# A change to a kernel

A Trainium2 kernel in raw Bass. Each change is traced through the code before it is run; then its result is given, and at the end why.

## The inputs

From the reference program:

~~~python
kernel_name = 'mk_adj_resnorm_d4_adj_64_10cda7'
~~~

The reference program's inputs, by name, type and shape:

~~~text
x: float32 [4096, 64]
adj: float32 [4096, 4096]
L0_gnn_weight: float32 [4, 64, 64]
L1_gnn_W_gat: float32 [64, 64]
L1_gnn_a_gat: float32 [128, 1]
L1_gnn_w_ih_e: float32 [192, 128]
L1_gnn_w_hh_e: float32 [192, 64]
L1_gnn_b_ih_e: float32 [192]
L1_gnn_b_hh_e: float32 [192]
L1_gnn_w_ih_n: float32 [192, 64]
L1_gnn_w_hh_n: float32 [192, 64]
L1_gnn_b_ih_n: float32 [192]
L1_gnn_b_hh_n: float32 [192]
L2_gnn_weight: float32 [64, 64]
L2_gnn_bias: float32 [64]
L3_gnn_weight: float32 [64, 64]
L3_gnn_bias: float32 [64]
~~~

## The kernel

This version passes the check below. Parts that the changes do not touch are left out, as marked.

~~~python
from contextlib import ExitStack
import numpy as np
import concourse.bass as bass
from concourse import mybir
ALU = mybir.AluOpType
ACT = mybir.ActivationFunctionType
AX_X = mybir.AxisListType.X
F32 = mybir.dt.float32
BF16 = mybir.dt.bfloat16
I16 = mybir.dt.int16
U8 = mybir.dt.uint8
P = 128
N = 4096
F = 64
NB = N // P
QC = 1024
NQ = N // QC
GB = 4
NS = NB // GB
HALF = 512
CB = QC // P
RING = 4
SLOTS = NQ * NS
# ... lines 24 to 38 left out
def adjacency_stack(nc, adjT, x, xT, cheb_w, gatWT, gat_a2, wieT, wheT, bie, bhe, winT, whnT, bin_, bhn,
                    w2, b2, w3, b3, out):
    adj_slots = adjT.rearrange("(g k p) (q c) -> p g k q c", k=GB, p=P, c=QC)
    codes_dram = nc.dram_tensor("codes", [SLOTS, 2, P, GB * HALF], U8, kind="Internal").ap()
    ctx = ExitStack()
    with ctx:
# ... lines 45 to 48 left out
        ps = ctx.enter_context(nc.psum_tensor("ps", [P, 8, HALF], F32))
        WORK = 26 * 1024
        ring = sb("ring", [P, RING, GB, QC])
        X = sb("X", [P, NB, F])
        Y = sb("Y", [P, NB, F])
        room_f = sb("room_f", [P, CB, F])
        stage_words = sb("stage_words", [P, 2 * GB * P])
        turn_in = sb("turn_in", [P, QC])
        diag = sb("diag", [P, NB])
        degrees = sb("degrees", [P, NB, 2])
        edge_sum = sb("edge_sum", [P, NB])
        stats = sb("stats", [P, 10, NB])
# ... lines 61 to 85 left out
        fold = sb("fold", [P, F])
        at = [0]
        def carve(words, reset=None):
            if reset is not None:
                at[0] = reset
            a = at[0]
            at[0] += words
            assert at[0] <= WORK, at[0]
            return work[:, a:a + words]
        T1 = carve(NB * F, 0).rearrange("p (b f) -> p b f", f=F)
        T2_words = carve(NB * F)
# ... lines 97 to 99 left out
        sets = [carve(2 * GB * QC // 2) for _ in range(2)]
        present, signs = (w.bitcast(BF16).rearrange("p (t k c) -> p t k c", t=2, k=GB) for w in sets)
        mask, later = (w[:, 0:GB * HALF].bitcast(BF16).rearrange("p (t k c) -> p t k c", t=2, k=GB) for w in sets)
        xT_parts = [w[0:F, GB * HALF:2 * GB * HALF] for w in sets]
        codes = carve(2 * GB * HALF // 4).bitcast(U8).rearrange("p (t k c) -> p t k c", t=2, k=GB)
        row_sum = carve(NQ * QC).rearrange("p (q c) -> p q c", c=QC)
        count_in = carve(QC)
        spare = work[:, WORK - 2 * GB * QC:WORK].rearrange("p (r k c) -> p r k c", r=2, k=GB)
        assert at[0] <= WORK - 2 * GB * QC
        more_words = carve(2 * 2 * QC // 2, 0)
        less_words = carve(2 * 2 * QC // 2)
        negs_words = carve(2 * 2 * QC)
        more, less = (w.bitcast(BF16).rearrange("p (t k c) -> p t k c", t=2, k=2) for w in (more_words, less_words))
        negs = negs_words.rearrange("p (t k c) -> p t k c", t=2, k=2)
        parts2 = carve(NB * 3 * F // 2).bitcast(BF16).rearrange("p (b n) -> p b n", n=3 * F)
        hid = carve(CB * 8 * F).rearrange("p (c g n) -> p c g n", c=CB, g=2)
        parts = carve(NB * 3 * F // 2).bitcast(BF16).rearrange("p (b n) -> p b n", n=3 * F)
        weighted_in = carve(QC)
        hT = carve(QC)[0:F + 1, :]
        h2T = carve(HALF)
        own = carve(GB * P).rearrange("p (k c) -> p k c", k=GB)
        shares = carve(CB * P).rearrange("p (c n f) -> p c n f", c=CB, n=2)
        small = carve(16 * 2 * CB).rearrange("p (i c n) -> p i c n", i=16, c=CB)
        gate_words = carve(CB * 2 * F)
# ... lines 124 to 132 left out
        fold_hi = carve(4 * HALF, 0).rearrange("p (i c) -> p i c", c=HALF)
        aggT = carve(N // 2)
        angles = carve(3 * QC).rearrange("p (u c) -> p u c", u=3)
        fold_odd = carve(8 * HALF).rearrange("p (i c) -> p i c", c=HALF)
        assert at[0] == 11 * QC
        U = carve(NB * U_COLS).rearrange("p (b f) -> p b f", f=U_COLS)
        U_E, U_POS, U_NEG, U_B, U_A = range(F, F + 5)
        dist_region = carve(N)
        UT = dist_region[0:ROWS, :]
        signs_w = dist_region[MOVE:MOVE + 3, 0:N // 2].bitcast(BF16)
        signs_m = dist_region[MOVE:MOVE + 3, N // 2:N].bitcast(BF16)
        VT = carve(N)[0:ROWS, :]
        logs = [stage_words[:], carve(QC), turn_in[:]]
        kc, kx = stats[:, 4, :], stats[:, 6, :]
        fold_lo = Y[:].rearrange("p b f -> p (b f)").rearrange("p (i c) -> p i c", c=HALF)
        folded = [(fold_odd[:, 0:4, :], fold_odd[:, 4:8, :]), (fold_lo, fold_hi)]
        x_moved = carve(NB * F).rearrange("p (b f) -> p b f", f=F)
        points = ring[:, 1, 2:4, :].rearrange("p k c -> p (k c)").rearrange("p (b f) -> p b f", f=F)
        rooms = [fold_odd[:, 4 * i:4 * i + 4, :].rearrange("p i c -> p (i c)").rearrange("p (b f) -> p b f", f=F)
                 for i in range(2)]
        def strip(quad):
            return ring[:, 2 + quad % 2].rearrange("p k (t c) -> p (k t) c", c=HALF)
        def strip_part(quad, t):
            return ring[:, 2 + quad % 2].rearrange("p k (i t c) -> p t (k i) c", i=2, t=2)[:, t]
        def own_blocks(slot, s):
            first = slot[:, 0, s * GB * P:(s * GB + 1) * P]
            return bass.AP(first.tensor, first.offset, [first.ap[0], (QC + P, GB), (1, P)])
# ... lines 160 to 172 left out
        units, off_units, own_units = [], [], []
        for five in range(UNITS // 5):
            for kind in "OODOD" if five < UNITS // 5 - 1 else "OOODD":
                left, stream = (off_left, off_units) if kind == "O" else (own_left, own_units)
                u = Unit(len(units), *left.pop(0))
                u.place = len(stream)
                stream.append(u)
                units.append(u)
# ... lines 181 to 184 left out
        ends = [u for u in units if u.last]
        for stream in (off_units, own_units):
            done = 0
            for u in stream:
                u.kept_before = done
                if u.last:
                    done = ends.index(u) + 1
        for u in units:
            u.sums = 4 if u.off else 5
            u.edges = ring[:, 0, u.place % 4, :] if u.off else ring[:, 1, u.place % 2, :]
        for u in off_units:
            u.offs = u.place
            u.quad = u.place // GB
            u.cols = slice(u.place % GB * P, (u.place % GB + 1) * P)
# ... lines 199 to 206 stand in the diff
        n = 0
        for quad, end in enumerate(quad_ends):
            n = max(n, end + 3, MOVED_AT[-1] + 2)
# ... lines 210 to 216 stand in the diff
            products_end.append(n - 1)
        def unit_at(n):
            return units[n] if 0 <= n < UNITS else None
        def off_at(n):
            u = unit_at(n)
            return u if u and u.off else None
        PAIRS = 2 * NS
        L2_TILES = [(Q, s) for part in ((0, 1, 2, 3), (4, 5), (6, 7)) for Q in (0, 1) for s in part]
        L2_TILES += [(Q, s) for Q in (2, 3) for s in range(NS)]
# ... lines 226 to 232 stand in the diff
        def dve_decays(i):
            return max(i - ACT_ONLY, 0)
        block = ctx.enter_context(nc.Block())
        loaded = [sem(f"loaded{r}") for r in range(RING)]
        consts_in = sem("consts_in")
# ... lines 238 to 305 left out
        sum2_copied = sem("sum2_copied")
        sum2_turned = sem("sum2_turned")
        sum2_read = sem("sum2_read")
# ... lines 309 to 317 left out
        dist_ready = sem("dist_ready")
        raised = sem("raised")
# ... lines 320 to 360 left out
        class Tile:
            def __init__(self, t):
                self.t = t
                self.p, rest = divmod(t, SLOTS)
# ... lines 365 to 373 left out
                self.ranked = self.t if self.p == 0 else self.t - SLOTS if self.p == 2 else None
# ... lines 375 to 377 left out
        tiles = [Tile(t) for t in range(3 * SLOTS)]
# ... lines 379 to 381 left out
        for a in tiles:
            want = (a.q, a.g)
            if a.t % SLOTS == 0:
# ... lines 385 to 392 left out
            else:
                a.slot = held.index(want)
# ... lines 395 to 397 left out
            a.room = ring[:, a.slot] if a.slot < RING else spare[:, a.slot - RING]
# ... lines 399 to 406 left out
        def _(sp):
            def wait_for_last_use(t):
                sp.wait_ge(tile_multiplied, t + 1)
                sp.wait_ge(tile_masked, t + 1)
                if t >= SLOTS:
                    sp.wait_ge(tile_signed, min(t + 1 - SLOTS, SLOTS))
            for a in tiles:
# ... lines 414 to 417 left out
                sp.dma_start(a.room, adj_slots[:, a.g:a.g + 1, :, a.q:a.q + 1, :].rearrange(
# ... lines 419 to 431 left out
            for u in range(2):
                sp.wait_ge(codes_stored[u], SLOTS * 16)
            sp.wait_ge(pair_used, 2 + 2 * SLOTS)
            for i, (Q, s) in enumerate(L2_TILES):
# ... lines 436 to 441 left out
                src = codes_dram[Q * NS + s:Q * NS + s + 1].rearrange("a h p n -> p (a h) n")
# ... lines 443 to 453 left out
            def load_strip(quad):
                J, I = units[quad_ends[quad]].J, units[quad_ends[quad]].I
                for t in range(2):
                    first = t * HALF + quad % 2 * 2 * P
                    src = adj_slots[:, I * 2:(I + 1) * 2, :, J:J + 1, first:first + 2 * P].rearrange(
                        "p g k b c -> p (g k) (b c)")
                    sp.dma_start(strip_part(quad, t), src).then_inc(strip_in[quad % 2], 16)
            sp.wait_ge(pair_used, 2 + 2 * (SLOTS - RING + 2))
# ... lines 462 to 465 left out
            for r in (2, 3):
                sp.wait_ge(pair_used, 2 + 2 * (SLOTS - RING + r + 1))
                load_strip(r - 2)
            turns = [(own_units[i - 2].n + 1, 0, i) for i in range(2, len(own_units))]
            turns += [(off_units[i - 3].n + 1, 1, i) for i in range(4, len(off_units), 2)]
            turns += [(quad_ends[q - 2] + 1, 2, q) for q in range(2, len(quad_ends))]
            for done, kind, i in sorted(turns):
# ... lines 473 to 482 left out
        def _(pool):
# ... lines 484 to 497 left out
            step(nc.gpsimd.memset(fold[:], 0.0))
            diagonal(fold[:], 0, 1.0, F)
            diagonal(fold[:], -F, 1.0, F)
# ... lines 501 to 517 left out
            for i in range(SLOTS):
# ... lines 519 to 523 left out
            def copy_last_signs(h):
                cols = slice(3 * QC + h * HALF, 3 * QC + (h + 1) * HALF)
                pool.wait_ge(ut_copied, 4 + h)
                nc.gpsimd.tensor_scalar(signs_w[:, cols], UT[F:F + 3, cols], -FAR / DIST_SCALE, None,
                                        ALU.mult).then_inc(last_signs_copied, 1)
                pool.wait_ge(vt_tail_copied, 4 + h)
                pool.wait_ge(last_signs_copied, 2 * h + 1)
                nc.gpsimd.tensor_copy(signs_m[:, cols], VT[F:F + 3, cols]).then_inc(last_signs_copied, 1)
                pool.wait_ge(last_signs_copied, 2 * h + 2)
            for u in units:
                pool.wait_ge(g_made, u.n + 1)
                if u.off:
                    pool.wait_ge(edges_in[0][u.place // 2 % 2], (u.place // 4 + 1) * 16)
# ... lines 537 to 545 stand in the diff
                if n == 0:
                    pe.wait_ge(weights_made, 1)
                if n >= 2:
                    pe.wait_ge(first_read, n - 1)
                pe.wait_ge(xT_in[n // 2], 16)
                for c in range(8):
                    b = n * 8 + c
                    part = xT_parts[n // 2][:, b % (NB // 2) * P:(b % (NB // 2) + 1) * P]
# ... lines 554 to 573 left out
            def count(a):
                u = a.t % 2
                pe.wait_ge(tile_masked, a.t + 1)
                pe.wait_ge(tile_signed, a.t - SLOTS + 1)
                if a.own:
                    pe.wait_ge(diag_masked, 2 * (2 * (a.turn - NQ) + a.g % 2 + 1))
                if a.s == 0:
                    if a.turn == NQ:
                        pe.wait_ge(codes_made, 2 * SLOTS)
                    else:
                        pe.wait_ge(counts_copied, a.turn - NQ)
                for k in (0, 2):
                    st, sp_ = a.s == 0 and k == 0, a.s == NS - 1 and k == 2
                    for h in range(2):
                        cols = slice(h * HALF, (h + 1) * HALF)
# ... lines 589 to 593 left out
            def turn(n):
                last = tiles[n * NS]
                pe.wait_ge(product_copied, 2 * (n + 1))
                for c in range(CB):
                    mm = nc.tensor.matmul(ps[:, last.banks + c // 4, (c % 4) * P:(c % 4 + 1) * P],
                                          turn_in[:, c * P:(c + 1) * P], turn_w[:, last.p, :], start=True, stop=True)
# ... lines 600 to 612 left out
            for a in tiles:
# ... lines 614 to 623 left out
                for pair in range(2):
                    for h in range(2):
                        start, stop = a.s == 0 and pair == 0, a.s == NS - 1 and pair == 1
                        cols = slice(h * HALF, (h + 1) * HALF)
                        for i in range(2):
                            k = 2 * pair + i
                            mm = nc.tensor.matmul(ps[i * F:(i + 1) * F, a.banks + h, :], rows_of(a, k),
                                                  a.room[:, k, cols], start=start, stop=stop)
# ... lines 632 to 634 left out
                if a.t == 2 * SLOTS:
# ... lines 636 to 646 left out
            pe.wait_ge(row_added, 4 * SLOTS)
            pe.wait_ge(codes_made, 4 * SLOTS)
            for b in range(NB):
# ... lines 650 to 663 left out
            def score(n):
# ... lines 665 to 668 left out
                for c in range(CB):
                    mm = nc.tensor.matmul(ps[:, 5, 2 * c:2 * c + 2], turn_in[:, c * P:(c + 1) * P], w_score[:],
# ... lines 671 to 679 left out
            def hidden(n, blocks):
                pe.wait_ge(sums_weighted, n + 1)
                pe.wait_ge(scores_read, n + 1)
                for c in blocks:
# ... lines 684 to 688 left out
                    nc.tensor.matmul(ps[:, bank, 0:3 * F], turn_in[:, cols], w_edge[:], start=False, stop=True,
# ... lines 690 to 692 left out
            def turn_rows(n):
# ... lines 694 to 696 left out
                for j in range(CB // 2):
                    two = Y[:, n * CB + 2 * j:n * CB + 2 * j + 2, :].rearrange("p c f -> p (c f)")
# ... lines 699 to 706 left out
            for q in range(NQ):
                for m in range(PAIRS):
# ... lines 709 to 727 left out
                    for i in range(2):
# ... lines 729 to 732 left out
                        for h in range(2):
                            cols = slice(h * HALF, (h + 1) * HALF)
# ... lines 735 to 747 left out
            def decayed(i):
                Q, s = L2_TILES[i]
                pe.wait_ge(part_made[1][2], s // 2 + 1)
                pe.wait_ge(decay_act, i + 1)
                pe.wait_ge(decay_pool, i + 1)
                if dve_decays(i + 1):
                    pe.wait_ge(decay_dve, dve_decays(i + 1))
                if s == 0 and Q < 2:
                    for copied in sums_copied:
                        pe.wait_ge(copied, 2 * NQ)
                if s == 0 and Q == 2:
                    pe.wait_ge(hid_read, NB)
                    pe.wait_ge(support_read, NQ)
                for k in range(GB):
                    for h in range(2):
                        w = decay[i % 2][:, k, h * HALF:(h + 1) * HALF].bitcast(BF16)
                        nc.tensor.matmul(ps[:, 2 * Q + h, :], parts2[:, s * GB + k, 0:2 * F], w,
                                         start=s == 0 and k == 0, stop=False)
                for k in (0, 2):
                    for h in range(2):
                        for t in range(2):
                            w = decay[i % 2][:, k + t, h * HALF:(h + 1) * HALF].bitcast(BF16)
                            mm = nc.tensor.matmul(ps[t * F:(t + 1) * F, 2 * Q + h, :],
                                                  parts2[:, s * GB + k + t, 2 * F:3 * F], w,
                                                  start=False, stop=s == NS - 1 and k == 2)
                mm.then_inc(decay_used, 1)
# ... lines 774 to 780 stand in the diff
                pe.wait_ge(ext_ready, n + 1)
                for c in range(CB):
                    mm = nc.tensor.transpose(ps[:, 2 * n + c // 4, (c % 4) * P:(c % 4 + 1) * P], U[:, n * CB + c, :],
                                             ident[:])
                mm.then_inc(uv_ready, 1)
# ... lines 786 to 789 left out
            def turn_last_nodes(h):
                if h == 0:
                    pe.wait_ge(ext_ready, NQ)
                    pe.wait_ge(moved_kept, NQ - 1)
                else:
                    wait_for_copies(4)
                for c in range(GB):
                    mm = nc.tensor.transpose(ps[:, 7, c * P:(c + 1) * P], U[:, 3 * CB + h * GB + c, :], ident[:])
                mm.then_inc(uv_ready, 1)
            turn_h(3)
            score(3)
            decayed(0)
            spread_shares(3)
            turn_rows(2)
            decayed(1)
            hidden(3, range(4))
            supports(2)
            hidden(3, range(4, CB))
            for i in range(2, 12):
# ... lines 809 to 820 stand in the diff
                if u.n >= 2:
                    pe.wait_ge(sum_made, u.n - 1)
                for h in range(2):
                    cols = slice(u.I * QC + h * HALF, u.I * QC + (h + 1) * HALF)
                    mm = nc.tensor.matmul(ps[:, u.banks + h, :], UT[:, u.rows * P:(u.rows + 1) * P], VT[:, cols],
                                          start=True, stop=True)
                mm.then_inc(dist_ready, 1)
            def push_apart(u):
# ... lines 829 to 833 left out
                for h in range(2):
                    cols = slice(u.I * QC + h * HALF, u.I * QC + (h + 1) * HALF)
                    mm = nc.tensor.matmul(ps[:, u.banks + h, :], signs_w[:, u.rows * P:(u.rows + 1) * P],
                                          signs_m[:, cols], start=False, stop=True, skip_group_check=True)
                mm.then_inc(far_added, 1)
            def move_x(n):
# ... lines 840 to 846 stand in the diff
                    b = n * CB + c
                    mm = nc.tensor.matmul(ps[:, 7, c * F:(c + 1) * F], UT[0:F, b * P:(b + 1) * P], w3_sb[:],
                                          start=True, stop=True)
                mm.then_inc(moved_made, 1)
            def turn_g(u, h):
                if h == 0:
                    pe.wait_ge(g_made, u.n + 1)
# ... lines 854 to 860 stand in the diff
                mm.then_inc(g_turned, 1)
            def gather(u):
                pe.wait_ge(weighted, u.n + 1)
                pe.wait_ge(points_made, 2 * (u.J + 1))
                if u.first and u.kept_before:
                    pe.wait_ge(direct_added, u.kept_before)
                for h in range(2):
                    mm = nc.tensor.matmul(ps[h * F:(h + 1) * F, u.sums, :], points[:, u.rows, :],
                                          u.edges[:, h * HALF:(h + 1) * HALF], start=u.first, stop=u.last)
                mm.then_inc(gathered, 1)
            def mirror_products(quad, c):
                u = units[quad_ends[quad]]
                if c == 0:
                    pe.wait_ge(points_made, 2 * (u.I + 1))
                    pe.wait_ge(mirror_weighted, 2 * GB * (quad + 1))
                    if quad:
                        pe.wait_ge(mirror_added, quad)
                    else:
                        pe.wait_ge(moved_kept, NQ)
                for t in range(2):
                    mm = nc.tensor.matmul(ps[t * F:(t + 1) * F, 7, 0:2 * P], points[:, u.I * CB + c, :],
                                          folded[quad % 2][c // 4][:, c % 4, t * 2 * P:(t + 1) * 2 * P],
# ... lines 883 to 890 stand in the diff
                if unit_at(n + 1):
                    distances(units[n + 1])
                if off_at(n - 2):
                    turn_g(units[n - 2], 1)
                if unit_at(n - 2):
                    gather(units[n - 2])
                for quad, c in products[n]:
                    mirror_products(quad, c)
                if off_at(n - 1):
# ... lines 900 to 907 stand in the diff
            for n in range(NQ):
                for j in range(GB):
                    for h in range(2):
                        cols = slice(n * HALF + j * P, n * HALF + (j + 1) * P)
                        mm = nc.tensor.matmul(ps[:, 2 * n + h, j * P:(j + 1) * P], aggT[h * F:(h + 1) * F, cols],
                                              spread[h * F:(h + 1) * F, :], start=True, stop=True)
                mm.then_inc(agg_turned, 1)
        def copy_product(act, n):
# ... lines 916 to 919 left out
            nc.scalar.activation(turn_in[:, HALF:QC], ps[:, last.banks + 1, :], ACT.Copy).then_inc(product_copied, 1)
        def split_act(act):
            for t in range(NQ + 2):
                for m in range(3):
                    n = t - m
                    if 0 <= n < NQ:
# ... lines 926 to 930 left out
                        rest = (Y if m else X)[:, blocks, :]
                        nc.scalar.activation(parts[:, blocks, m * F:(m + 1) * F], rest, ACT.Copy).then_inc(
# ... lines 933 to 937 left out
        def _(act):
# ... lines 939 to 971 left out
            def make_signs(a):
                u = a.t % 2
                waits_for_tile(act, a)
                if a.t - SLOTS >= 2:
                    act.wait_ge(counts_made, a.t - SLOTS - 1)
                else:
                    act.wait_ge(first_read, 5)
                    act.wait_ge(rank_ready, 2 * SLOTS)
                nc.scalar.activation(signs[:, u].rearrange("p k c -> p (k c)"), a.room.rearrange("p k c -> p (k c)"),
                                     ACT.Sign).then_inc(tile_signed, 1)
            def copy_counts(n):
# ... lines 983 to 985 left out
                nc.scalar.activation(count_in, ps[:, 6:8, :].rearrange("p h c -> p (h c)"), ACT.Copy).then_inc(
# ... lines 987 to 997 left out
            for u in range(2):
                act.wait_ge(codes_stored[u], SLOTS * 16)
# ... lines 1000 to 1003 left out
            def copy_sums(n):
# ... lines 1005 to 1007 left out
                nc.scalar.activation(weighted_in[:, HALF:QC], ps[:, 1, :], ACT.Copy).then_inc(sums_copied[1], 1)
                nc.scalar.activation(turn_in[:, HALF:QC], ps[:, 3, :], ACT.Copy).then_inc(sums_copied[1], 1)
            def copy_h(n):
# ... lines 1011 to 1013 left out
                nc.scalar.activation(hT[0:F, :], ps[0:F, 6:8, :].rearrange("p h c -> p (h c)"), ACT.Copy).then_inc(
# ... lines 1015 to 1019 left out
            def read_hidden(n, blocks):
                if n:
                    act.wait_ge(layer1_sum, n)
                for c in blocks:
# ... lines 1024 to 1026 left out
                    nc.scalar.activation(hid[:, c, :, 2 * F:4 * F], halves[:, :, 2 * F:4 * F], ACT.Copy).then_inc(
# ... lines 1028 to 1035 left out
            def copy_rows(n):
# ... lines 1037 to 1039 left out
                nc.scalar.activation(h2T, ps[:, 4, :], ACT.Copy).then_inc(h2T_copied, 1)
            def read_supports(n):
# ... lines 1042 to 1044 left out
                nc.scalar.activation(support[:].rearrange("p c f -> p (c f)"), ps[:, 4, :], ACT.Copy,
                                     scale=CODE_SCALE).then_inc(support_read, 1)
            def part2(n, m):
# ... lines 1048 to 1052 left out
                nc.scalar.activation(parts2[:, blocks, m * F:(m + 1) * F], support[:], ACT.Copy).then_inc(
# ... lines 1054 to 1086 left out
            def make_decays(i):
# ... lines 1088 to 1091 left out
                nc.scalar.activation(decay[i % 2][:, 0:blocks, :].rearrange("p k (h c) -> p k h c", h=2),
                                     code_in[:, i % RING, :, 0:blocks, :].rearrange("p h k c -> p k h c"), ACT.Copy,
                                     scale=128.0).then_inc(decay_act, 1)
            def copy_sums2(Q):
                act.wait_ge(decay_used, ends_at(Q) + 1)
                if Q:
                    act.wait_ge(sum2_turned, Q)
                else:
                    act.wait_ge(hid_ready, NB)
                nc.scalar.activation(turn_in[:, HALF:QC], ps[:, 2 * Q + 1, :], ACT.Copy).then_inc(sum2_copied, 1)
            def root2(g):
                quarters_in = GROUPS[g]
                blocks = slice(quarters_in[0] * CB, (quarters_in[-1] + 1) * CB)
                act.wait_ge(var_made[2], quarters_in[-1] + 1)
                nc.scalar.activation(stats[:, 4, blocks], stats[:, 3, blocks], ACT.Ln).then_inc(root2_made, 1)
                act.wait_ge(root2_made, 2 * g + 1)
                nc.scalar.activation(stats[:, 5, blocks], stats[:, 4, blocks], ACT.Exp, scale=-0.5).then_inc(
                    root2_made, 1)
            def copy_nodes(n):
                act.wait_ge(vt_copied, n + 1)
                cols = slice(n * QC, (n + 1) * QC)
                banks = ps[:, 2 * n:2 * n + 2, :].rearrange("p h c -> p (h c)")
                nc.scalar.activation(UT[:, cols], banks[0:ROWS], ACT.Copy, scale=-2.0 * DIST_SCALE).then_inc(
                    ut_copied, 1)
                nc.scalar.activation(VT[F:ROWS, cols], banks[MOVE:U_COLS], ACT.Copy).then_inc(vt_tail_copied, 1)
                nc.scalar.activation(signs_w[:, cols], banks[F:F + 3], ACT.Copy, scale=2.0 * FAR).then_inc(
                    signs_copied, 1)
                nc.scalar.activation(signs_m[:, cols], banks[MOVE:MOVE + 3], ACT.Copy).then_inc(signs_copied, 1)
# ... lines 1120 to 1148 left out
            for i in range(14, SLOTS):
                make_decays(i)
                if i in SUM_AT:
                    copy_sums2(SUM_AT.index(i))
                if i in ROOT_AT:
# ... lines 1154 to 1160 stand in the diff
                nc.scalar.activation(UT[:, cols], ps[0:ROWS, 7, :], ACT.Copy, scale=-2.0 * DIST_SCALE).then_inc(
                    ut_copied, 1)
                nc.scalar.activation(VT[F:ROWS, cols], ps[MOVE:U_COLS, 7, :], ACT.Copy).then_inc(vt_tail_copied, 1)
            def raise_dist(u):
                act.wait_ge(dist_ready, u.n + 1)
# ... lines 1166 to 1169 left out
            raise_dist(units[0])
            copy_nodes(2)
            for n in range(LAST_PERIOD):
# ... lines 1173 to 1178 left out
                if u:
                    act.wait_ge(prod_made, u.n + 1)
                    nc.scalar.activation(u.log, u.log, ACT.Ln, bias=TINY_PROD, scale=1.0).then_inc(log_made, 1)
                    if u.n >= 3:
                        act.wait_ge(weighted, u.n - 2)
                        w = units[u.n - 3]
                        if w.off:
                            act.wait_ge(g_turned, 2 * w.offs + 2)
                    act.wait_ge(log_made, u.n + 1)
                    nc.scalar.activation(u.angle, u.log, ACT.Exp, scale=0.5).then_inc(root_made, 1)
                if unit_at(n + 1):
# ... lines 1190 to 1199 stand in the diff
                for c in range(CB):
                    b = n * CB + c
                    ins = nc.scalar.activation(Y[:, b, :], ps[:, 2 * n + c // GB, c % GB * P + F:(c % GB + 1) * P],
                                               ACT.Copy, scale=kc[:, b:b + 1])
                ins.then_inc(sums_scaled, 1)
# ... lines 1205 to 1219 left out
            def square_rows(n):
                act.wait_ge(centred, n + 1)
                blocks = slice(n * CB, (n + 1) * CB)
                nc.scalar.activation(rooms[1][:, blocks, :], Y[:, blocks, :], ACT.Square).then_inc(far_squared, 1)
            def scale_rows(n):
# ... lines 1225 to 1232 left out
                for b in range(n * CB, (n + 1) * CB):
                    ins = nc.scalar.activation(X[:, b, :], Y[:, b, :], ACT.Copy, scale=stats[:, 8, b:b + 1])
# ... lines 1235 to 1256 left out
        def _(dve):
# ... lines 1258 to 1265 left out
            def norm_sums(n, squares):
# ... lines 1267 to 1272 left out
                rows = Y[:, blocks, :]
# ... lines 1274 to 1285 left out
            def norm_rows(l, n):
                blocks = slice(n * CB, (n + 1) * CB)
                V.tensor_tensor(X[:, blocks, :], Y[:, blocks, :],
# ... lines 1289 to 1294 left out
            def make_weights():
                dve.wait_ge(consts_in, N_PUTS * 16)
                dve.wait_ge(consts_made, 1)
                for p in range(3):
                    V.tensor_copy(turn_w[:, p, 0:F], fold[:])
# ... lines 1300 to 1309 left out
                V.tensor_copy(spread[:, 0:F], fold[:])
# ... lines 1311 to 1313 left out
            def read_first(n):
                dve.wait_ge(first_ready, n + 1)
                V.tensor_tensor(Y[:, n * 8:(n + 1) * 8, :], ps[:, 4 + n % 2, :].rearrange("p (c f) -> p c f", f=F),
# ... lines 1317 to 1326 left out
            def copy_product_dve(n):
# ... lines 1328 to 1331 left out
                V.tensor_copy(turn_in[:, 0:HALF], ps[:, last.banks, :]).then_inc(product_copied, 1)
            def read_turned(n):
# ... lines 1334 to 1345 left out
                V.tensor_tensor(Y[:, last.blocks, :], turned_rows[:, :, F:2 * F], Y[:, last.blocks, :],
# ... lines 1347 to 1355 left out
            def add_rows(a, k):
                edges = a.room[:, k, :]
# ... lines 1358 to 1365 left out
            def make_masks(a):
# ... lines 1367 to 1369 left out
                if n == SLOTS:
                    dve.wait_ge(counts_made, SLOTS)
                first = a.half * HALF
                V.tensor_scalar(mask[:, u], a.room[:, :, first:first + HALF], 0.0, None, ALU.not_equal).then_inc(
# ... lines 1374 to 1387 left out
            def make_presence(a):
                u, n = a.t % 2, a.t - SLOTS
                if n >= 2:
                    dve.wait_ge(counts_made, n - 1)
                else:
                    dve.wait_ge(rank_ready, 2 * SLOTS)
                V.tensor_scalar(present[:, u], a.room, 0.0, None, ALU.not_equal).then_inc(mask_made, 1)
# ... lines 1395 to 1397 left out
                dve.wait_ge(mask_made, SLOTS + n + 1)
# ... lines 1399 to 1427 left out
            V.tensor_copy(edge_sum[:], ps[:, 2, 0:NB]).then_inc(rows_read, 1)
            def split():
                for t in range(NQ + 1):
                    for m in range(2):
                        n = t - m
                        if 0 <= n < NQ:
# ... lines 1434 to 1437 left out
                            V.tensor_tensor(Y[:, blocks, :], (Y if m else X)[:, blocks, :],
# ... lines 1439 to 1456 left out
            def copy_sums(n):
# ... lines 1458 to 1460 left out
                V.tensor_copy(weighted_in[:, 0:HALF], ps[:, 0, :]).then_inc(sums_copied[0], 1)
                V.tensor_copy(turn_in[:, 0:HALF], ps[:, 2, :]).then_inc(sums_copied[0], 1)
# ... lines 1463 to 1516 left out
            def end_gate(n):
# ... lines 1518 to 1521 left out
                V.tensor_tensor(Y[:, blocks, :], gate[:, :, 0, :], X[:, blocks, :], ALU.add).then_inc(layer1_sum, 1)
            def centre_rows(l, n):
# ... lines 1524 to 1526 left out
                step(V.tensor_reduce(stats[:, 0, blocks], Y[:, blocks, :], AX_X, ALU.add))
                step(V.tensor_scalar(stats[:, 1, blocks], stats[:, 0, blocks], 1.0 / F, None, ALU.mult))
                step(V.tensor_tensor(Y[:, blocks, :], Y[:, blocks, :],
                                     stats[:, 1, blocks].unsqueeze(2).broadcast_to(wide), ALU.subtract))
            def row_spread(l, n):
                step = row_step(l, n, 3)
                blocks = slice(n * CB, (n + 1) * CB)
                step(V.tensor_tensor(square_rooms[l], Y[:, blocks, :], Y[:, blocks, :], ALU.mult))
# ... lines 1535 to 1537 left out
            def scale_rows1(n):
# ... lines 1539 to 1542 left out
                V.tensor_tensor(Y[:, blocks, :], Y[:, blocks, :],
# ... lines 1544 to 1604 left out
                dve.wait_ge(decay_used, i - 1)
                V.tensor_scalar(decay[i % 2][:, 2, :].rearrange("p (h c) -> p h c", h=2),
                                code_in[:, i % RING, :, 2, :], 128.0, None, ALU.mult).then_inc(decay_dve, 1)
            def copy_sums2(Q):
                dve.wait_ge(decay_used, ends_at(Q) + 1)
                if Q:
                    dve.wait_ge(sum2_turned, Q)
                else:
                    dve.wait_ge(hid_ready, NB)
                V.tensor_copy(turn_in[:, 0:HALF], ps[:, 2 * Q, :]).then_inc(sum2_copied, 1)
            def scale2(g):
                count = [g * SCALE2_STEPS]
                def step(ins):
                    count[0] += 1
                    ins.then_inc(scale2_steps, 1)
                    dve.wait_ge(scale2_steps, count[0])
                blocks = slice(GROUPS[g][0] * CB, (GROUPS[g][-1] + 1) * CB)
                tmp, total, var, room2, inv, norm2, gap, row_scale = (
                    stats[:, i, blocks] for i in (0, 2, 3, 4, 5, 6, 7, 9))
# ... lines 1624 to 1631 left out
                step(V.tensor_scalar(gap, norm2, -1.0, 1.0, ALU.mult, ALU.add))
                step(V.scalar_tensor_tensor(room2, gap, -1.0, gap, ALU.mult, ALU.max))
# ... lines 1634 to 1638 left out
                step(V.tensor_scalar(U[:, blocks, U_POS], gap, 0.0, None, ALU.is_ge))
                step(V.tensor_scalar(U[:, blocks, U_NEG], gap, 0.0, None, ALU.is_lt))
# ... lines 1641 to 1644 left out
                for n in GROUPS[g]:
                    rows = slice(n * CB, (n + 1) * CB)
                    V.tensor_tensor(U[:, rows, 0:F], Y[:, rows, :],
                                    stats[:, 9, rows].unsqueeze(2).broadcast_to(wide), ALU.mult).then_inc(ext_ready, 1)
            def copy_nodes(n):
                dve.wait_ge(uv_ready, n + 1)
                V.tensor_copy(VT[0:F, n * QC:(n + 1) * QC],
                              ps[0:F, 2 * n:2 * n + 2, :].rearrange("p h c -> p (h c)")).then_inc(vt_copied, 1)
            def copy_last_nodes(h):
                dve.wait_ge(uv_ready, 4 + h)
                V.tensor_copy(VT[0:F, 3 * QC + h * HALF:3 * QC + (h + 1) * HALF], ps[0:F, 7, :]).then_inc(vt_copied, 1)
# ... lines 1656 to 1662 stand in the diff
                                ALU.add).then_inc(bias_added, 1)
                centre_rows(2, Q)
            copy_sums(3)
            join_gate(2)
            end_gate(2)
# ... lines 1668 to 1689 left out
            for i in range(14, SLOTS):
                make_decays(i)
                if i in SUM_AT:
                    copy_sums2(SUM_AT.index(i))
                if i in READ_AT:
                    read_sums2(READ_AT.index(i))
                if i in SPREAD_AT:
                    row_spread(2, SPREAD_AT.index(i))
                if i in SCALE_AT:
# ... lines 1699 to 1705 stand in the diff
                V.scalar_tensor_tensor(u.log, ps[:, u.banks:u.banks + 2, :].rearrange("p h c -> p (h c)"), 0.0, u.log,
                                       ALU.max, ALU.mult).then_inc(prod_made, 1)
            def mirror_weights(u, h):
                dve.wait_ge(g_turned, 2 * u.offs + h + 1)
                if u.place % GB == 0 and h == 0:
                    dve.wait_ge(strip_in[u.quad % 2], (u.quad // 2 + 1) * 32)
                    if u.quad >= 2:
                        dve.wait_ge(mirrored, u.quad - 1)
                V.tensor_tensor(folded[u.quad % 2][h][:, :, u.cols], ps[:, 6, :].rearrange("p (b c) -> p b c", c=P),
                                strip(u.quad)[:, h * GB:(h + 1) * GB, u.cols], ALU.mult).then_inc(mirror_weighted, 1)
# ... lines 1716 to 1721 left out
            def add_direct(u):
                dve.wait_ge(gathered, u.n + 1)
                wait_for_sums()
                sums = aggT[:, u.I * HALF:(u.I + 1) * HALF]
                V.tensor_tensor(sums, sums, ps[:, u.sums, :], ALU.add).then_inc(direct_added, 1)
                sums_added[0] += 1
            def add_mirror(quad, u):
                dve.wait_ge(mirrored, quad + 1)
                wait_for_sums()
                first = u.J * HALF + quad % 2 * 2 * P
# ... lines 1732 to 1734 left out
            def keep_moved(n):
                dve.wait_ge(moved_made, n + 1)
                V.tensor_copy(x_moved[:, n * CB:(n + 1) * CB, :].rearrange("p c f -> p (c f)"),
# ... lines 1738 to 1744 left out
            def make_scales():
# ... lines 1746 to 1748 left out
                step(V.tensor_scalar(kx, gap, MIN_NORM, -0.5, ALU.max, ALU.mult))
                step(V.tensor_tensor(kx, kx, stats[:, 0, :], ALU.mult))
                step(V.tensor_tensor(kc, kx, U[:, :, U_A], ALU.mult))
                step(V.tensor_tensor(kc, kc, gap, ALU.mult))
                V.tensor_scalar(kc, kc, -DIST_SCALE, None, ALU.mult).then_inc(scales_made, 1)
            multiply(units[0])
            make_points(0)
            copy_nodes(2)
            for n in range(LAST_PERIOD):
# ... lines 1758 to 1760 left out
                if n - 1 in products_end[:-1]:
                    quad = products_end.index(n - 1)
                    add_mirror(quad, units[quad_ends[quad]])
# ... lines 1764 to 1768 left out
                if off_at(n - 2):
                    mirror_weights(units[n - 2], 0)
                u = unit_at(n)
                if u:
                    dve.wait_ge(root_made, u.n + 1)
                    dve.wait_ge(far_added, u.n + 1)
                    V.scalar_tensor_tensor(u.angle, ps[:, u.banks:u.banks + 2, :].rearrange("p h c -> p (h c)"), 0.0,
                                           u.angle, ALU.max, ALU.add).then_inc(sum_made, 1)
# ... lines 1777 to 1796 stand in the diff
                    make_scales()
                if off_at(n - 2):
                    mirror_weights(units[n - 2], 1)
            add_mirror(len(quad_ends) - 1, units[quad_ends[-1]])
            dve.wait_ge(direct_added, len(ends))
            dve.wait_ge(mirror_added, len(quad_ends))
# ... lines 1803 to 1805 left out
            move, room = rooms
            def move_rows(n):
# ... lines 1808 to 1810 left out
                step(V.tensor_tensor(room[:, blocks, 0:F - 1], X[:, blocks, 1:F], sums[:, :, 0:F - 1], ALU.mult))
                step(V.tensor_scalar(room[:, blocks, F - 1:F], sums[:, :, F - 1:F], -0.5, None, ALU.mult))
                dve.sem_inc(sums_read, 1)
                step(V.tensor_reduce(stats[:, 0, blocks], room[:, blocks, :], AX_X, ALU.add))
                step(V.tensor_tensor(stats[:, 0, blocks], stats[:, 0, blocks], kx[:, blocks], ALU.mult))
                for b in range(n * CB, (n + 1) * CB):
                    ins = V.scalar_tensor_tensor(move[:, b, :], x_moved[:, b, :], stats[:, 0, b:b + 1], b3_sb[:],
# ... lines 1818 to 1820 left out
                V.tensor_tensor(move[:, blocks, :], move[:, blocks, :], Y[:, blocks, :], ALU.add).then_inc(move_made, 1)
            def sum_move(n):
                blocks = slice(n * CB, (n + 1) * CB)
                dve.wait_ge(move_squared, n + 1)
                step(V.tensor_reduce(stats[:, 1, blocks], room[:, blocks, :], AX_X, ALU.add))
# ... lines 1826 to 1847 left out
            def add_rows3(n):
                blocks = slice(n * CB, (n + 1) * CB)
                dve.wait_ge(move_made, n + 1)
                for b in range(n * CB, (n + 1) * CB):
                    ins = V.scalar_tensor_tensor(Y[:, b, :], move[:, b, :], stats[:, 5, b:b + 1], X[:, b, :],
                                                 ALU.mult, ALU.add)
                step(ins)
                step(V.tensor_reduce(stats[:, 9, blocks], Y[:, blocks, :], AX_X, ALU.add))
                step(V.tensor_scalar(stats[:, 9, blocks], stats[:, 9, blocks], 1.0 / F, None, ALU.mult))
                V.tensor_tensor(Y[:, blocks, :], Y[:, blocks, :],
                                stats[:, 9, blocks].unsqueeze(2).broadcast_to([P, CB, F]), ALU.subtract).then_inc(
                                    centred, 1)
            def sum_spread(n):
                blocks = slice(n * CB, (n + 1) * CB)
                dve.wait_ge(far_squared, n + 1)
                V.tensor_reduce(stats[:, 7, blocks], room[:, blocks, :], AX_X, ALU.add).then_inc(spread_summed, 1)
# ... lines 1864 to 1890 left out
def lay_out(x, adj, L0_gnn_weight, L1_gnn_W_gat, L1_gnn_a_gat, L1_gnn_w_ih_e, L1_gnn_w_hh_e, L1_gnn_b_ih_e,
# ... lines 1892 to 1895 left out
    def nodes(a):
        return np.ascontiguousarray(np.asarray(a).reshape(NB, P, F).transpose(1, 0, 2))
# ... lines 1898 to 1908 left out
def kernel(**inputs):
# ... lines 1910 to 1915 left out
    out = nc.dram_tensor("out_nodes", (P, NB, F), F32, kind="ExternalOutput").ap()
# ... lines 1917 to 1919 left out
~~~

## The check

Each version is built for the chip and then run in the instruction-level simulator with its race detector on. The run must end, and the outputs must be finite and agree with the reference within bounds. A version can fail by a data race, a semaphore race, a deadlock, NaN or inf, wrong values, a read of memory that it has not written, or a refusal by the build. The simulator fills memory that was never written with NaN and refuses most reads of bytes that still belong to an earlier tile.

## Change 1, to the kernel above

~~~diff
--- before.py
+++ after.py
@@ -199,8 +199,9 @@
         quad_ends = [u.n for u in off_units if u.place % GB == GB - 1]
         LAST_PERIOD = UNITS + 3
         COPIED = (1, 2, 3, 5)
-        MOVED_AT = (1, 2, 3, 9)
+        MOVED_AT = (2, 3, 4, 10)
         ROWS_AT = 4
+        LAST_AT = 6
         POINTS_AT = [1, 8, 11]
         products = [[] for _ in range(LAST_PERIOD)]
         products_end = []
@@ -210,7 +211,7 @@
             left = list(range(CB))
             while left:
                 turns = sum(units[i].off for i in (n - 1, n - 2) if i < UNITS)
-                room = len(left) if end == quad_ends[-1] else 2 if turns == 2 or quad == 0 else 1
+                room = len(left) if end == quad_ends[-1] else 3 if quad == 0 else 2 if turns == 2 else 1
                 products[n] += [(quad, c) for c in left[:room]]
                 left = left[room:]
                 n += 1
@@ -226,7 +227,8 @@
         def ends_at(Q):
             return L2_TILES.index((Q, NS - 1))
         SUM_AT, READ_AT, SPREAD_AT = (15, 17, 25), (17, 19, 27), (18, 20, 28)
-        TURN_AT, OUT_AT = (22, 23, 31), (24, 25)
+        TURN_AT, OUT_AT = (22, 23, 30), (24, 25)
+        FOLD_BANKS = (0, 2, 4, 7)
         GROUPS = ((0, 1), (2,), (3,))
         ROOT_AT, SCALE_AT = (21, 29), (22, 30)
         ACT_ONLY = 8
@@ -537,9 +539,9 @@
                 else:
                     pool.wait_ge(edges_in[1][u.place % 2], (u.place // 2 + 1) * 16)
                 nc.gpsimd.tensor_tensor(u.edges, u.edges, u.angle, ALU.mult).then_inc(weighted, 1)
-                if u.n in (8, 10):
+                if u.n in (LAST_AT + 3, LAST_AT + 5):
                     pool.wait_ge(weighted, u.n + 1)
-                    copy_last_signs((u.n - 8) // 2)
+                    copy_last_signs((u.n - LAST_AT - 3) // 2)
         @block.tensor
         def _(pe):
             def first(n):
@@ -774,7 +776,7 @@
             def fold_sums(Q):
                 pe.wait_ge(sum2_copied, 2 * (Q + 1))
                 for c in range(CB):
-                    mm = nc.tensor.matmul(ps[:, 2 * Q, c * F:(c + 1) * F], turn_in[:, c * P:(c + 1) * P], fold[:],
+                    mm = nc.tensor.matmul(ps[:, FOLD_BANKS[Q], c * F:(c + 1) * F], turn_in[:, c * P:(c + 1) * P], fold[:],
                                           start=True, stop=True)
                 mm.then_inc(sum2_turned, 1)
             def turn_nodes(n):
@@ -809,12 +811,6 @@
                 decayed(i)
             turn_rows(3)
             supports(3)
-            for i in range(12, SLOTS):
-                decayed(i)
-                if i in SUM_AT:
-                    fold_sums(SUM_AT.index(i))
-                if i in TURN_AT:
-                    turn_nodes(TURN_AT.index(i))
             def distances(u):
                 if u.first:
                     wait_for_copies(COPIED[u.I])
@@ -840,7 +836,7 @@
                 if n:
                     pe.wait_ge(moved_kept, n)
                 else:
-                    pe.wait_ge(sum2_copied, 2 * NQ)
+                    pe.wait_ge(sum2_read, NQ)
                 if n >= 2:
                     wait_for_copies(COPIED[n])
                 for c in range(CB):
@@ -854,7 +850,7 @@
                 if u.offs or h:
                     pe.wait_ge(mirror_weighted, 2 * u.offs + h)
                 else:
-                    pe.wait_ge(sum2_read, NQ)
+                    pe.wait_ge(sum2_copied, 2 * NQ)
                 for c in range(GB):
                     mm = nc.tensor.transpose(ps[:, 6, c * P:(c + 1) * P],
                                              u.angle[:, (h * GB + c) * P:(h * GB + c + 1) * P], ident[:])
@@ -883,8 +879,14 @@
                                           start=c == 0, stop=c == CB - 1)
                 if c == CB - 1:
                     mm.then_inc(mirrored, 1)
-            distances(units[0])
-            fold_sums(NQ - 1)
+            for i in range(12, SLOTS - 1):
+                decayed(i)
+                if i in SUM_AT:
+                    fold_sums(SUM_AT.index(i))
+                if i in TURN_AT:
+                    turn_nodes(TURN_AT.index(i))
+                if i == SLOTS - 3:
+                    distances(units[0])
             for n in range(LAST_PERIOD):
                 if unit_at(n):
                     push_apart(units[n])
@@ -900,8 +902,12 @@
                     turn_g(units[n - 1], 0)
                 if n in MOVED_AT:
                     move_x(MOVED_AT.index(n))
-                if n in (5, 7):
-                    turn_last_nodes((n - 5) // 2)
+                if n in (LAST_AT, LAST_AT + 2):
+                    turn_last_nodes((n - LAST_AT) // 2)
+                if n == 0:
+                    decayed(SLOTS - 1)
+                if n == 1:
+                    fold_sums(NQ - 1)
             pe.wait_ge(sum_made, UNITS)
             pe.wait_ge(direct_added, len(ends))
             pe.wait_ge(mirror_added, len(quad_ends))
@@ -1154,7 +1160,6 @@
                     root2(ROOT_AT.index(i))
                 if i - 1 in OUT_AT:
                     copy_nodes(OUT_AT.index(i - 1))
-            copy_sums2(NQ - 1)
             def copy_last_nodes(h):
                 act.wait_ge(vt_copied, 4 + h)
                 cols = slice(3 * QC + h * HALF, 3 * QC + (h + 1) * HALF)
@@ -1190,10 +1195,12 @@
                     raise_dist(units[n + 1])
                 if u:
                     nc.scalar.activation(u.log, u.log, ACT.Exp, scale=-0.5).then_inc(inv_made, 1)
-                if n == 3:
+                if n == 0:
+                    copy_sums2(NQ - 1)
+                if n == 4:
                     root2(2)
-                if n in (6, 8):
-                    copy_last_nodes((n - 6) // 2)
+                if n in (LAST_AT + 1, LAST_AT + 3):
+                    copy_last_nodes((n - LAST_AT) // 2)
             def scale_sums(n):
                 act.wait_ge(sums_read, n + 1)
                 act.wait_ge(scales_made, 1)
@@ -1656,7 +1663,7 @@
             def read_sums2(Q):
                 dve.wait_ge(sum2_turned, Q + 1)
                 blocks = slice(Q * CB, (Q + 1) * CB)
-                V.tensor_tensor(Y[:, blocks, :], ps[:, 2 * Q, :].rearrange("p (c f) -> p c f", f=F), Y[:, blocks, :],
+                V.tensor_tensor(Y[:, blocks, :], ps[:, FOLD_BANKS[Q], :].rearrange("p (c f) -> p c f", f=F), Y[:, blocks, :],
                                 ALU.add).then_inc(sum2_read, 1)
                 dve.wait_ge(sum2_read, Q + 1)
                 V.tensor_tensor(Y[:, blocks, :], Y[:, blocks, :], b2_sb[:].unsqueeze(1).broadcast_to(wide),
@@ -1699,7 +1706,7 @@
                     scale2(SCALE_AT.index(i))
                 if i in OUT_AT:
                     copy_nodes(OUT_AT.index(i))
-            copy_sums2(NQ - 1)
+            gap = stats[:, 7, :]
             gap = stats[:, 7, :]
             def multiply(u):
                 dve.wait_ge(raised, u.n + 1)
@@ -1777,20 +1784,22 @@
                 if unit_at(n + 1):
                     multiply(units[n + 1])
                 if n == 0:
+                    copy_sums2(NQ - 1)
+                if n == 1:
                     read_sums2(NQ - 1)
-                if n == 1:
+                if n == 2:
                     row_spread(2, NQ - 1)
-                if n == 2:
+                if n == 3:
                     dve.wait_ge(decay_used, SLOTS)
                     V.memset(aggT[:], 0.0).then_inc(sums_cleared, 1)
-                if n == 4:
+                if n == 5:
                     scale2(2)
                 if ROWS_AT <= n < ROWS_AT + NQ:
                     norm_rows(2, n - ROWS_AT)
                 if n - 1 in MOVED_AT:
                     keep_moved(MOVED_AT.index(n - 1))
-                if n in (6, 8):
-                    copy_last_nodes((n - 6) // 2)
+                if n in (LAST_AT + 1, LAST_AT + 3):
+                    copy_last_nodes((n - LAST_AT) // 2)
                 if n in POINTS_AT:
                     make_points(POINTS_AT.index(n) + 1)
                 if n == POINTS_AT[-1] + 2:
~~~

### Trace

1. Hunks in order.
- Schedule constants: `MOVED_AT` becomes (2, 3, 4, 10) and `LAST_AT = 6` is new. The mirror rate `room` becomes 3 for quad 0 and 2 when both turns are present.
- `TURN_AT[2]` goes from 31 to 30. `FOLD_BANKS = (0, 2, 4, 7)` moves the fourth fold from bank 6 to bank 7.
- Pool: the last signs are still made at units 9 and 11 (`LAST_AT + 3`, `+ 5`), previously 8 and 10.
- `fold_sums` and `read_sums2` use `FOLD_BANKS[Q]`.
- `move_x(0)` waits for `sum2_read` NQ. The first `turn_g` waits for `sum2_copied` 2*NQ. These two waits are exchanged.
- PE: the decay loop stops at 30, `distances(units[0])` is issued at i == 29, `decayed(31)` ends period 0 and `fold_sums(3)` ends period 1.
- ACT and DVE: `copy_sums2(3)` moves into period 0. The reads and norms that follow move one period later.
- DVE: a repeated `gap = stats[:, 7, :]`, which changes nothing.

2. Loop counts. SLOTS = 4 * 8 = 32, so `range(12, SLOTS - 1)` runs 12 to 30, and 31 comes in period 0. Each tile is multiplied once. `SUM_AT` (15, 17, 25) and `TURN_AT` (22, 23, 30) all lie inside the loop, so no fold or turn is skipped.

3. Does `turn_nodes(2)` at i = 30 deadlock? It waits for `ext_ready` 3, which DVE gives in `scale2(1)` at i = 30 (`SCALE_AT` = (22, 30)). That needs `root2(1)`, which ACT does at i = 29. `make_decays(31)` needs `decay_used` 30, which `decayed(29)` gives. Every producer comes earlier, so there is no cycle on these lines.

4. Banks of the fourth fold. `decayed(31)` ends the Q = 3 sums in banks 6 and 7. Both `copy_sums2(3)` wait for `decay_used` `ends_at(3) + 1` = 32. `fold_sums(3)` waits for `sum2_copied` 8, so bank 7 has been copied before it is overwritten. `turn_g(units[0], 0)` writes bank 6 in period 1 after the same count 8. `move_x(0)` in bank 7 waits for `sum2_read` 4, which follows the DVE read. The exchanged waits match the new bank.

5. Does the late `decayed(31)` read SBUF already reused? `more_words` and `less_words` take words 0 to 4095 and `negs` 4096 to 8191. `parts2` has 32 * 192 / 2 = 3072 words, 8192 to 11263. The new tenants are `fold_hi` 0 to 2047, `aggT` 2048 to 4095, `angles` 4096 to 7167 and `fold_odd` 7168 to 11263. `parts2` meets only `fold_odd`, whose first mirror write needs `g_turned`, and hence `sum2_copied` 8, after decay 31. The memset of `aggT` keeps `dve.wait_ge(decay_used, SLOTS)`. The definition of `decay` is left out, so its overlap with `angles` cannot be decided here.

6. `turn_in` is the other operand that now lives longer. `copy_sums2(3)` writes both halves of it in period 0, and `fold_sums(3)` reads `turn_in[:, c * P:(c + 1) * P]` at the end of PE period 1. But `logs = [stage_words[:], carve(QC), turn_in[:]]` makes `turn_in` the third log room. The assignment of `u.log` is left out. Three rooms in rotation, as with the three `angles`, give unit 2 `turn_in`.

7. Who writes unit 2's log, and when? In ACT period n, `raise_dist(units[n + 1])` runs, so `raise_dist(units[2])` is in period 1. Its printed wait is `act.wait_ge(dist_ready, u.n + 1)`, here 3. `multiply` then works in place on `u.log`, with `prod_made` following, so `raise_dist` is the step that fills this room.

8. Old order: PE issued `distances(units[0])`, then `fold_sums(NQ - 1)`, then the loop with `distances(units[2])` in period 1. The Trainium skill's page on TensorE says that matmuls start and complete in program order, so `dist_ready` 3 used to imply that the fold had finished reading `turn_in`. That closed the hazard without a separate wait.

9. New order in PE period 1: `push_apart(units[1])`, `distances(units[2])`, then `turn_g(units[0], 0)` if unit 0 is off (the pattern begins with "O"), and only then `fold_sums(3)`. Now `dist_ready` 3 comes before the fold. ACT may write `turn_in` for unit 2 while PE has not begun, or is still in, the eight matmuls that read it. The Trainium skill's overview states that engines run in parallel and order only through semaphores.

10. Does another wait close it? The printed ACT waits of period 1 before `raise_dist(units[2])` are `prod_made` 2 and `log_made`. `prod_made` 2 comes from `multiply(units[1])`, which DVE issues in period 0 before its own `copy_sums2(3)`. `distances(units[2])` additionally waits for `sum_made` 1, also before that copy. So neither the DVE copy into `turn_in[:, 0:HALF]` nor the PE fold is ordered before the ACT write. The four lines left out of `raise_dist` must hold its activation and any reuse guard. Whether they also wait for `sum2_turned` 4 cannot be read; the old order did not need such a wait, and the diff does not add one.

11. Could DVE be late in practice? Its copy needs `decay_used` 32, given after `distances(units[1])`, and `turn_in` is then read by PE after `sum2_copied` 8. ACT proceeds independently to the write. The overlap does not need an exotic schedule. Its symptom without a detector would be wrong layer-2 sums in quarter 3, but the unordered accesses are met first.

12. Remaining places. `copy_last_nodes` at 7 and 9 gives (7 - 6) // 2 = 0 and (9 - 6) // 2 = 1, which is correct. The Pool signs at units 9 and 11 give halves 0 and 1. `turn_last_nodes(0)` in period 6 waits for `moved_kept` 3; `move_x(2)` is in period 4 and is kept in DVE period 5. `move_x(3)` in period 10 follows the second half in period 8. `root2(2)` at 4 follows `row_spread` at 2, and `scale2(2)` at 5 precedes the turn at 6. These counts agree.

13. Weighing: semaphore counts, banks and the moved norms fit. The fault found is `turn_in`, which is both the input of the delayed fold and the log room of unit 2, with the ordering through PE program order removed. The forecast is a data race on `turn_in` between the ACT write and the fold's reads, and with the DVE copy. The doubt lies in the lines left out that assign logs or guard `raise_dist`.

Verdict before the run: it fails with a data race (chance of passing: 17 in 100).

### Result

The version failed with a data race.

~~~text
RaceCondition: Single-core race (core 0)
WRITE(turn_in) without proper synchronization with prior op READ(turn_in) which is PE instruction #4834, but this WRITE is only synchronized with PE instructions through #4829.
Prior Instruction I-6896 :  PE Matmult wait:S[sum2_copied]>=8 out=[dt.float32@ps_set+3584:[[4096, 128], [1, 64]]] in=[dt.float32@fold_set:[[64, 128], [1, 64]], dt.float32@turn_in_set:[[1024, 128], [1, 128]]] start_tensor_calc=True stop_tensor_calc=True tile_size=(128, 128) tile_position=(0, 0) 
Current Instruction I-9756 : ACT Activation wait:S[dist_ready]>=3 out=[dt.float32@turn_in_set:[[1024, 128], [1, 1024]]] in=[dt.float32@ps_set:[[4096, 128], [1, 1024]], 0.25, 1, 0] func=ActivationFunctionType.Relu  update:S[raised]++1
~~~

## Trying a fix

Step 9 found it. The message's prior read is `fold_sums(3)` (`sum2_copied`>=8, bank 7); the current write is `raise_dist(units[2])` (`dist_ready`>=3). PE #4834 lies beyond ACT's bound, #4829. Issuing the fold before `distances(units[2])` makes `dist_ready` 3 cover it.

~~~diff
--- before.py
+++ after.py
@@ -891,4 +891,6 @@
                 if unit_at(n):
                     push_apart(units[n])
+                if n == 1:
+                    fold_sums(NQ - 1)
                 if unit_at(n + 1):
                     distances(units[n + 1])
@@ -907,6 +909,4 @@
                 if n == 0:
                     decayed(SLOTS - 1)
-                if n == 1:
-                    fold_sums(NQ - 1)
             pe.wait_ge(sum_made, UNITS)
             pe.wait_ge(direct_added, len(ends))
~~~

`dist_ready` 3 again follows all eight fold reads, and the fold's wait for `sum2_copied` 8 orders both copies before the log write. No deadlock shows: those copies come in period 0 and need only PE work of period 0. Bank 7 has no new user between. What remains is a second fault in left-out lines, such as the overlap of late decay buffers with `angles`. Chance of passing: 80 in 100.

The patched version passed the check.

The run confirms that the fold's place on PE decides; the patched version was not run on a chip. The patch cures the fault and keeps `fold_sums(3)` in period 1. It gives up the change's order there: `distances(units[2])` and `turn_g(units[0], 0)` now queue behind the fold's wait for both copies. A wait for `sum2_turned` NQ in `raise_dist`, for unit 2, is another place, untested.

## Why change 1 failed

A buffer may be refilled only after its last reader, and when that reader is on another compute engine, a wait of the writer's engine, or a barrier, must cover that reader. `dist_ready` covers a fold only if PE issues the fold before the matmul that raises it. In the passing kernel the fold stood before the period loop, so program order on PE put its reads before the increment of `dist_ready` that ACT waits for.

A chip could be harmed too: the Trainium skill's overview has engines run in parallel and order only through semaphores, so logs could replace fold inputs. Not run on hardware.

The trace in hindsight. Step 9 decided it, with step 8 naming the order that had protected `turn_in`. Step 6 inferred the log rotation, and the message's write to `turn_in` confirms it for unit 2. Step 10 left open the unseen lines of `raise_dist`; the message settles that nothing there orders the write after the fold. Step 5 left the overlap of `decay` with `angles` open, and the patched version passes with that order unchanged. Step 1 says too much in that all the norms move one period later: `ROWS_AT` stays 4, so `norm_rows` keeps its periods. The second conflict, ACT against the DVE copy into `turn_in`, is not named by the message. It is likely, and the patched version orders it as well: the fold waits for `sum2_copied` 8 before PE reaches the matmuls that raise `dist_ready` to 3.

To carry over. When an instruction that reads a shared buffer is moved later on a compute engine's queue, check whether the buffer's next writer on another engine was relying on a semaphore increment of that queue that covered the read only because it came after it in program order.
